# A change to a kernel

A Trainium2 kernel in raw Bass. Each change is traced through the code before it is run; then its result is given, and at the end why.

## The inputs

From the reference program:

~~~python
kernel_name = 'mk_conv_preact_d2_conv_nchw256_r2_5adcac'
_drawn_inputs = setup_inputs
def setup_inputs(seed: int=0):
    np.random.seed(seed)
    _w = jnp.asarray
    def _rec_inputs():
        import jax
        import jax.numpy as jnp
        _gk = jax.random.key(seed)
        x = -0.0003929 + 0.9999 * jax.random.normal(jax.random.fold_in(_gk, 1), (16, 128, 32, 32), jnp.float32)
        return x
    x = _rec_inputs()
    def _L0_conv_setup():
        import jax, jax.numpy as jnp
        import numpy as np
        from jax import lax
        BN_EPS = 1e-05
        key = jax.random.key(seed)
        ks = jax.random.split(key, 4)
        B, C1, H, W = (16, 128, 32, 32)
        E, C2, K = (4, 128, 3)
        x = jax.random.normal(ks[0], (B, C1, H, W), dtype=jnp.float32)
        w_route = jax.random.normal(ks[1], (E, C1), dtype=jnp.float32) * 0.02
        b_route = jnp.zeros((E,), dtype=jnp.float32)
        w_experts = jax.random.normal(ks[2], (E, C2, C1, K, K), dtype=jnp.float32) * 0.02
        bn_gamma = jnp.ones((C2,), dtype=jnp.float32)
        bn_beta = jnp.zeros((C2,), dtype=jnp.float32)
        bn_mean = jnp.zeros((C2,), dtype=jnp.float32)
        bn_var = jnp.ones((C2,), dtype=jnp.float32)
        return {'x': x, 'w_route': w_route, 'b_route': b_route, 'w_experts': w_experts, 'bn_gamma': bn_gamma, 'bn_beta': bn_beta, 'bn_mean': bn_mean, 'bn_var': bn_var}
    _L0_conv_all = _L0_conv_setup()
    _L0_conv_in = {k: v for k, v in _L0_conv_all.items() if k in ('w_route', 'b_route', 'w_experts', 'bn_gamma', 'bn_beta', 'bn_mean', 'bn_var')}
    del _L0_conv_all
    def _L1_conv_setup():
        import jax, jax.numpy as jnp
        import numpy as np
        key = jax.random.key(seed)
        kx, kw = jax.random.split(key)
        x = jax.random.normal(kx, (32, 128, 56, 56), dtype=jnp.float32)
        W = jax.random.normal(kw, (128, 128, 3, 3), dtype=jnp.float32)
        return {'x': x, 'W': W}
    _L1_conv_all = _L1_conv_setup()
    _L1_conv_in = {k: v for k, v in _L1_conv_all.items() if k in ('W',)}
    del _L1_conv_all
    return {'x': x, 'L0_conv_w_route': _L0_conv_in['w_route'], 'L0_conv_b_route': _L0_conv_in['b_route'], 'L0_conv_w_experts': _L0_conv_in['w_experts'], 'L0_conv_bn_gamma': _L0_conv_in['bn_gamma'], 'L0_conv_bn_beta': _L0_conv_in['bn_beta'], 'L0_conv_bn_mean': _L0_conv_in['bn_mean'], 'L0_conv_bn_var': _L0_conv_in['bn_var'], 'L1_conv_W': _L1_conv_in['W']}
def setup_inputs(seed=0):
    import zlib
    import numpy as np
    out = dict(_drawn_inputs(seed))
    spreads = {'L0_conv_b_route': (0.0, 0.381),
     'L0_conv_bn_gamma': (1.0, 0.2),
     'L0_conv_bn_beta': (0.0, 0.1),
     'L0_conv_bn_mean': (0.0, 0.1),
     'L0_conv_bn_var': (1.0, 0.2)}
    factors = {'L0_conv_w_route': 52.774}
    for name, (base, spread) in spreads.items():
        noise = np.random.default_rng([zlib.crc32(name.encode()), seed]).standard_normal(out[name].shape)
        drawn = base * np.exp(spread * noise) if base else spread * noise
        out[name] = jnp.asarray(drawn.astype(out[name].dtype))
    for name, factor in factors.items():
        out[name] = (out[name] * factor).astype(out[name].dtype)
    return out
~~~

## The kernel

This version passes the check below. Parts that the changes do not touch are left out, as marked.

~~~python
from contextlib import ExitStack
import numpy as np
import concourse.bass as bass
from concourse import mybir
F32 = mybir.dt.float32
F16 = mybir.dt.float16
I32 = mybir.dt.int32
ALU = mybir.AluOpType
ACT = mybir.ActivationFunctionType
B, C, H, W = 16, 128, 32, 32
E, K = 4, 3
HW = H * W
GSIZE = 4
PH = H + 2
KCO = K * C
BANK = 512
GN_EPS = 1e-5
BN_EPS = 1e-5
ACT_SCALE = 256.0
TILES, TROWS = H // 4, 4
POINTS = 6
M1, M2, P1, P2, P0, PINF = range(POINTS)
INVERSE_SCALE = -1.0 / 6.0
K_ZERO, K_INF = -1.5, -6.0
P1_SUM = 6.0
G0, G2, G1 = 0, 1, 2
KX_ORDER = (1, 0, 2)
KX_PLACE = {kx: n for n, kx in enumerate(KX_ORDER)}
DIRECT_PARTS = ((G1, 0, 1), (G1, 1, 3), (G0, 0, 3), (G2, 0, 3))
SLOT_ROW = {G0: 0, G1: 1, G2: 2}
TAP_ORDER = (4, 3, 5, 1, 0, 2, 7, 6, 8)
MID, IN = 0, 1
LAG = 3
CHAINS = B + LAG
LATE = 1
LAST_TILES = 6
LAST_ROWS = LAST_TILES * TROWS
LAST_REST = H - LAST_ROWS + 1
LAST_SCALE = 64.0
RING = 3
QUARTERS = 4
WARM = (40, 8, 15, 26)
FIRST_MIX = tuple((p, x) for p in range(4) for x in (1, 2, 3))
P_GAMMA, P_BETA, P_MEAN, P_VAR, P_WROUTE, P_BROUTE, P_COLS = 0, 1, 2, 3, 4, 8, 12
def build(nc, x, w_experts, w_sign, params, out):
# ... lines 46 to 49 left out
    with ExitStack() as ctx:
        def sb(name, shape, dt=F32):
            return ctx.enter_context(nc.sbuf_tensor(name, shape, dt))
        def psum(name, shape):
            return ctx.enter_context(nc.psum_tensor(name, shape, F32))
        def sem(name):
            return ctx.enter_context(nc.semaphore(name))
        X = sb("X", [C, B, PH, W])
        we = sb("we", [C, K, K, E, C])
        U = [sb(f"U{p}", [C, K, KCO]) for p in range(RING)]
        UM = [sb(f"UM{p}", [C, 4, KCO]) for p in range(2)]
# ... lines 61 to 64 left out
        V = [sb(f"V{p}", [C, TILES, POINTS, W]) for p in range(2)]
# ... lines 66 to 129 left out
        pc = psum("pc", [C, 2, BANK])
# ... lines 131 to 153 left out
        var_mid_ready = sem("var_mid_ready")
        gnm_ready = sem("gnm_ready")
        base_ready = sem("base_ready")
        gdev2_ready = sem("gdev2_ready")
# ... lines 158 to 160 left out
        spread_ready = sem("spread_ready")
        gvar_ready = sem("gvar_ready")
        ve_ready = sem("ve_ready")
        rstd_ready = sem("rstd_ready")
# ... lines 165 to 175 left out
        xn_ready = sem("xn_ready")
        centre_ready = sem("centre_ready")
        pads_ready = sem("pads_ready")
        xn_top_ready = sem("xn_top_ready")
# ... lines 180 to 220 left out
        ND = 1
        DVE_RESIDUAL = (0, B - 1)
        def img(i):
            return X[:, i, 1:1 + H, :].rearrange("p h w -> p (h w)")
        def quarter(q):
            n = HW // QUARTERS
            return img(0)[:, q * n:(q + 1) * n]
        def flat(ap):
            return ap.rearrange("p a b -> p (a b)")
        def flat3(ap):
            return ap.rearrange("p t k w -> p (t k w)")
        def wait(eng, s, n):
            if n > 0:
                eng.wait_ge(s, n)
        def rank(t):
            return max(t - ND, 0)
        def mixes_before(t):
            return len(DIRECT_PARTS) * (E - 1) * min(t, ND) + (E - 1) * rank(t)
        def firsts_before(t):
            return len(DIRECT_PARTS) * min(t, ND) + rank(t)
        def kernel_part(u, part):
            slot, a, b = DIRECT_PARTS[part]
            return u[:, slot, a * C:b * C].rearrange("p (k n) -> p k n", k=b - a)
        def expert_part(e, part):
            slot, a, b = DIRECT_PARTS[part]
            return we[:, slot, a:b, e, :]
        def expert(e):
            return we[:].rearrange("p g k e n -> p (g k) e n")[:, :, e, :]
        def nine(u):
            return u[:].rearrange("p g (k n) -> p (g k) n", k=K)
        def tap_weights(row, kx):
            return row[:, KX_PLACE[kx] * C:(KX_PLACE[kx] + 1) * C]
        def direct_bank(i):
            return (pc, pd)[i + 2 - ND]
        def cols(c):
            return (IN if c < LAG else MID), (2 if c < B else 1)
        def small_bank(c):
            return pc[:, c - 1, :] if c in (1, 2) else ps[:]
        def in_one(c):
            return LAG <= c < CHAINS - 1
        def nm(c, k):
            return stats[:, c, k:k + 1]
        def spread(c, k):
            return stats[:, c, 3 - k:4 - k]
        def gstats(c, a, b, step=1):
            return small_bank(c)[:, 256 + 4 * c + a:256 + 4 * c + b:step]
        def gnm(c, k):
            return gstats(c, k, k + 1)
        def gvar(c, k):
            return gstats(c, 3 - k, 4 - k)
        def gnm_chain(c):
            return c + 1 if c < LAG else LAG + 1
        def logits(c):
            return flat3(pa[:])[:, 0:E] if c == 0 else small_bank(c)[:, 128 + E * c:128 + E * (c + 1)]
        def dma_added_before(i):
            return sum(1 for j in range(i % 2, i, 2) if j not in DVE_RESIDUAL)
        def h_before(i):
            return sum(1 for j in DVE_RESIDUAL if j < i)
        def wait_h(eng, i):
            if i == B - 1:
                eng.wait_ge(h_ready, h_before(i) + 2)
            elif i in DVE_RESIDUAL:
                eng.wait_ge(h_ready, h_before(i) + 1)
            else:
                eng.wait_ge(added[i % 2], 16 * (dma_added_before(i) + 1))
        def silus(i):
            return i + 1 + (i == B - 1)
        def his(i):
            return i + 2
        def plane(part, i):
            return part[i % 2][:, 0:HW].rearrange("p (h w) -> p h w", w=W)
        def last_points(part):
            n = LAST_TILES * POINTS * W
            return part[(B - 1) % 2][:, 0:n].rearrange("p (t k w) -> p t k w", k=POINTS, w=W)
        def last_rest(part):
            n = LAST_TILES * POINTS * W
            return part[(B - 1) % 2][:, n:n + LAST_REST * W].rearrange("p (h w) -> p h w", w=W)
        def columns_to(c):
            return sum(cols(k)[1] - cols(k)[0] for k in range(1, c + 1))
        def mixed_to(part, x):
            return FIRST_MIX.index((part, x)) + 1
        def reach(k, first, last, size):
            return max(first, 1 - k), min(last, size + 1 - k)
# ... lines 304 to 306 left out
            def load(i):
                sp.dma_start(img(i), x_v[i, :, :]).then_inc(x_loaded[i], 16)
            def load_part(part):
                slot, a, b = DIRECT_PARTS[part]
                sp.dma_start(we[:, slot, a:b, :, :], w_experts[:, SLOT_ROW[slot], a:b, :, :]) \
                  .then_inc(we_loaded[part], 16)
# ... lines 313 to 328 left out
                sp.dma_start(out_v[i, :, :], img(i)).then_inc(h_stored[i], 16)
            sp.wait_ge(out_ready, 2)
            sp.dma_start(out_v[B - 1, :, 0:LAST_ROWS * W], img(B - 1)[:, 0:LAST_ROWS * W]).then_inc(stored, 16)
            sp.wait_ge(stored, 32)
            for p in range(2):
                sp.wait_ge(out_added[p], 16 * ((B - LATE + 1 - p) // 2))
        @block.gpsimd
        def _(pool):
            g = nc.gpsimd
            def power(c):
                a, b = cols(c)
                if c == 0:
                    pool.wait_ge(first_ve_ready, 1)
                else:
                    pool.wait_ge(ve_ready, c)
                g.tensor_tensor(rstd[:, c, a:b], ve[:, c, a:b], nhalf[:, a:b], ALU.pow).then_inc(rstd_ready, 1)
            def residual(i):
                pool.wait_ge(silu_ready, silus(i))
                g.dma_start(img(i), flat3(y[i % 2][:]), accum_op=ALU.add).then_inc(added[i % 2], 16)
            def add_output(i):
                pool.wait_ge(h_stored[i], 16)
                pool.wait_ge(evacuated, i + 1)
                g.dma_start(out_v[i, :, :], ev[i % 2][:], accum_op=ALU.add).then_inc(out_added[i % 2], 16)
            g.memset(nhalf[:], -0.5).then_inc(zeroed, 1)
            g.memset(ones16[:], 1.0).then_inc(zeroed, 1)
            g.memset(ones[:], 1.0).then_inc(zeroed, 1)
            g.memset(epsilon[:, 0:1], GN_EPS / ACT_SCALE ** 2).then_inc(zeroed, 1)
            g.iota(gdist[:], [[GSIZE, C // GSIZE], [0, GSIZE]], base=0, channel_multiplier=-1) \
             .then_inc(gdist_ready, 1)
            g.memset(xn[:, 0:PH:PH - 1, :], 0.0).then_inc(zeroed, 1)
            g.memset(epsilon[:, 1:2], GN_EPS / LAST_SCALE ** 2).then_inc(zeroed, 1)
            pool.wait_ge(gmat_ready, 1)
            g.iota(gdist[:], [[1, C]], base=0, channel_multiplier=-1).then_inc(gdist_ready, 1)
            pool.wait_ge(zeroed, 1)
            pool.wait_ge(bn_ve_ready, 1)
            g.tensor_tensor(bn_rs[:], bn_ve[:], nhalf[:, 0:1], ALU.pow).then_inc(bn_rs_ready, 1)
            for c in range(LAG):
                power(c)
            for t in range(ND):
                if t not in DVE_RESIDUAL:
                    residual(t)
            for t in range(1, B + 1):
                power(t + LAG - 1)
                if 0 <= t - 2 < B - LATE:
                    add_output(t - 2)
                if ND <= t < B and t not in DVE_RESIDUAL:
                    residual(t)
        @block.tensor
        def _(pe):
            mm_ = nc.tensor.matmul
            def warm(products):
                for n in range(products):
                    mm_(pd[:, 0, 0:C], ones16[:], ones16[:], start=True, stop=True)
            def first_group_mean():
                pe.wait_ge(agg_ready, 1)
                mm_(gnm(0, IN), gneg[:], agg[0][:, 0:1], start=True, stop=True).then_inc(gnm_ready, 1)
            def wait_bank(c):
                if c > 2:
                    wait(pe, nbias_mid_ready, c - LAG)
                    pe.wait_ge(nbias_in_ready, 1)
                    pe.wait_ge(centre_ready, 2 * (min(c, B) - 1))
                    pe.wait_ge(dev_ready, min(c, B) - 1)
                    pe.wait_ge(th_ready, min(c, B))
            def group_mean(c):
                k = cols(c)[0]
                if k == IN:
                    pe.wait_ge(nm_in_ready, c + 1)
                else:
                    pe.wait_ge(nm_mid_ready, c - LAG + 1)
                wait_bank(c)
                mm_(gnm(c, k), gmat[:], nm(c, k), start=True, stop=True).then_inc(gnm_ready, 1)
            def group_var(c):
                k = cols(c)[0]
                if c == 0:
                    pe.wait_ge(first_spread_ready, 1)
                else:
                    pe.wait_ge(spread_ready, columns_to(c))
                data = first_spread_col[:] if c == 0 else spread(c, k)
                mm_(gvar(c, k), gmat[:], data, start=True, stop=True).then_inc(gvar_ready, 1)
            def group_stats(c):
                if c < B:
                    pe.wait_ge(nm_in_ready, c + 1)
                pe.wait_ge(nm_mid_ready, c - LAG + 1)
                pe.wait_ge(spread_ready, columns_to(c))
                wait_bank(c)
                step = 1 if c < B else 3
                mm_(gstats(c, 0, 4, step), gmat[:], stats[:, c, 0:4:step], start=True, stop=True).then_inc(gvar_ready, 1)
            def route_logits(i):
                pe.wait_ge(pooled_ready, i + 1)
                mm_(logits(i), ones[:], pooled[:, i, :], start=True, stop=True).then_inc(logits_ready, 1)
            def direct_part(i, part, half, some=slice(None)):
                slot, a, b = DIRECT_PARTS[part]
                taps = KX_ORDER[a:b]
                ky = SLOT_ROW[slot]
                last = part == len(DIRECT_PARTS) - 1
                if half == 0:
                    pe.wait_ge(xn_top_ready, 1)
                else:
                    pe.wait_ge(xn_ready, 1)
                pe.wait_ge(mixed, mixed_to(part, E - 1))
                r0, r1 = reach(ky, half * (H // 2), (half + 1) * (H // 2), H)
                rows = direct_bank(i)[:, half, :].rearrange("p (h w) -> p h w", w=W)
                for kx in taps[some]:
                    c0, c1 = reach(kx, 0, W, W)
                    mm = mm_(rows[:, r0 - half * (H // 2):r1 - half * (H // 2), c0:c1],
                             tap_weights(U[i % RING][:, slot, :], kx),
                             xn[:, r0 + ky:r1 + ky, c0 + kx - 1:c1 + kx - 1],
                             start=(part == 0), stop=(last and kx == taps[-1]))
                if last and kx == taps[-1]:
                    mm.then_inc(direct_ready, 1)
            def point(t, bank, j, k, weights):
                for n, kx in enumerate(KX_ORDER):
                    c0, c1 = reach(kx, 0, W, W)
                    mm = mm_(bank[:, :, j, c0:c1], tap_weights(weights, kx),
                             V[t % 2][:, :, k, c0 + kx - 1:c1 + kx - 1], start=(n == 0), stop=(n == K - 1))
                return mm
            def minus_points(t):
                r = rank(t)
                pe.wait_ge(v_ready, 5 * r + 2)
                wait(pe, minus_ready, r)
                for j, k in enumerate((M1, M2)):
                    pe.wait_ge(kernel_ready, 4 * r + k + 1)
                    mm = point(t, pb, j, k, UM[t % 2][:, k, :])
                mm.then_inc(m_ready, 1)
            def plus_points(t):
                r = rank(t)
                pe.wait_ge(v_ready, 5 * r + 4)
                wait(pe, sums_ready, 2 * r)
                for j, k in enumerate((P1, P2)):
                    pe.wait_ge(kernel_ready, 4 * r + k + 1)
                    mm = point(t, pa, j, k, UM[t % 2][:, k, :])
                mm.then_inc(m_ready, 1)
            def end_points(t):
                r = rank(t)
                pe.wait_ge(v_ready, 5 * r + 5)
                wait(pe, y_ready, 4 * r)
                for j, (k, slot) in enumerate(((P0, G0), (PINF, G2))):
                    mm = point(t, pe_, j, k, U[t % RING][:, slot, :])
                mm.then_inc(m_ready, 1)
            def product(i, part, tap, first, last):
                ky, kx = tap // K, tap % K
                r0, r1 = reach(ky, first // W, last // W, H)
                c0, c1 = reach(kx, 0, W, W)
                rows = pc[:, first // BANK, 0:last - first].rearrange("p (h w) -> p h w", w=W)
                mm = mm_(rows[:, r0 - first // W:r1 - first // W, c0:c1], ws[:, tap * C:(tap + 1) * C],
                         plane((hi, lo)[part], i)[:, r0 + ky - 1:r1 + ky - 1, c0 + kx - 1:c1 + kx - 1],
                         start=(part == 0 and tap == TAP_ORDER[0]), stop=(part == 1 and tap == TAP_ORDER[-1]))
                if part == 1 and tap == TAP_ORDER[-1]:
                    mm.then_inc(conv_ready, 1)
            def sign_half(i, part, half, taps=TAP_ORDER):
                if part == 0:
                    pe.wait_ge(hi_ready, 1 if i == half == 0 else his(i))
                    if half == 0:
                        wait(pe, evacuated, min(i, B - LATE))
                else:
                    pe.wait_ge(lo_ready, i + 1)
                for tap in taps:
                    product(i, part, tap, half * BANK, (half + 1) * BANK)
            def last_pair(part, n):
                r = rank(B)
                bank, points = ((pb, (M1, M2)), (pa, (P1, P2)), (pe_, (P0, PINF)))[n]
                if part == 0:
                    pe.wait_ge(last_hi_ready, n + 1)
                    if n == 0:
                        pe.wait_ge(sign_points_ready, 4)
                        pe.wait_ge(minus_ready, r)
                    elif n == 1:
                        pe.wait_ge(sums_ready, 2 * r)
                    else:
                        pe.wait_ge(y_ready, 4 * r + 2)
                else:
                    pe.wait_ge(last_lo_ready, n + 1)
                for j, k in enumerate(points):
                    weights = ws[:, (k - P0) * 2 * KCO:((k - P0) * 2 + 1) * KCO] if k >= P0 else wpoint[:, k, :]
                    for m, kx in enumerate(KX_ORDER):
                        c0, c1 = reach(kx, 0, W, W)
                        mm = mm_(bank[:, 0:LAST_TILES, j, c0:c1], weights[:, kx * C:(kx + 1) * C],
                                 last_points((hi, lo)[part])[:, :, k, c0 + kx - 1:c1 + kx - 1],
                                 start=(part == j == m == 0), stop=(part == j == 1 and m == K - 1))
                if part == 1:
                    mm.then_inc(last_m_ready, 1)
            def last_residual():
                pe.wait_ge(silu_ready, 1)
                pe.wait_ge(eye_ready, 1)
                pe.wait_ge(h_ready, h_before(B - 1) + 2)
                mm_(pd[:, 0, 0:(H - LAST_ROWS) * W], eye[:], img(B - 1)[:, LAST_ROWS * W:HW], start=True, stop=False)
            def last_direct(part):
                (pe.wait_ge(last_hi_ready, 4) if part == 0 else pe.wait_ge(last_lo_ready, 4))
                rows = pd[:, 0, 0:(H - LAST_ROWS) * W].rearrange("p (h w) -> p h w", w=W)
                for tap in TAP_ORDER:
                    ky, kx = tap // K, tap % K
                    r0, r1 = reach(ky, LAST_ROWS, H, H)
                    c0, c1 = reach(kx, 0, W, W)
                    first = r0 + ky - 1 - (LAST_ROWS - 1)
                    mm = mm_(rows[:, r0 - LAST_ROWS:r1 - LAST_ROWS, c0:c1], ws[:, tap * C:(tap + 1) * C],
                             last_rest((hi, lo)[part])[:, first:first + r1 - r0, c0 + kx - 1:c1 + kx - 1],
                             start=False, stop=(part == 1 and tap == TAP_ORDER[-1]))
                if part == 1:
                    mm.then_inc(last_m_ready, 1)
            def sign_conv_last():
                for n in range(2):
                    last_pair(0, n)
                    last_pair(1, n)
                last_direct(0)
                last_direct(1)
                last_pair(0, 2)
                last_pair(1, 2)
            pe.wait_ge(zeroed, 2)
            warm(WARM[0])
            pe.wait_ge(zeroed, 3)
            pe.wait_ge(gmat_ready, 2)
            first_group_mean()
            warm(WARM[1])
            group_var(0)
            warm(WARM[2])
            route_logits(0)
            warm(WARM[3])
            direct_part(0, 0, 0)
            direct_part(0, 0, 1)
            direct_part(0, 1, 0)
            group_mean(1)
            direct_part(0, 1, 1, slice(0, 1))
            group_var(1)
            direct_part(0, 1, 1, slice(1, 2))
            direct_part(0, 2, 0, slice(0, 2))
            route_logits(1)
            direct_part(0, 2, 0, slice(2, 3))
            group_mean(2)
            direct_part(0, 2, 1)
            direct_part(0, 3, 0, slice(0, 1))
            group_var(2)
            direct_part(0, 3, 0, slice(1, 3))
            direct_part(0, 3, 1, slice(0, 1))
            route_logits(2)
            direct_part(0, 3, 1, slice(1, 3))
            for t in range(1, B + 1):
                c = t + LAG - 1
                if t < B:
                    minus_points(t)
                    if t > 1:
                        group_stats(c)
                        sign_half(t - 2, 1, 1, TAP_ORDER[-1:])
                    plus_points(t)
                    if t == 1:
                        group_stats(c)
                    end_points(t)
                if t == 1:
                    pe.wait_ge(ws_ready, 1)
                if t == B:
                    sign_conv_last()
                elif t == B - 1:
                    sign_half(t - 1, 0, 0)
                    sign_half(t - 1, 0, 1, TAP_ORDER[:5])
                    group_mean(c + 1)
                    sign_half(t - 1, 0, 1, TAP_ORDER[5:])
                    sign_half(t - 1, 1, 0, TAP_ORDER[:5])
                    last_residual()
                    group_var(c + 1)
                    sign_half(t - 1, 1, 0, TAP_ORDER[5:])
                    sign_half(t - 1, 1, 1)
                else:
                    sign_half(t - 1, 0, 0)
                    sign_half(t - 1, 0, 1)
                    if c < B:
                        route_logits(c)
                    sign_half(t - 1, 1, 0)
                    sign_half(t - 1, 1, 1, TAP_ORDER[:-1])
        @block.scalar
        def _(act):
            activation = nc.scalar.activation
            def mean_in(i):
                act.wait_ge(x_loaded[i], 16)
                wait(act, nm_in_ready, i)
                activation(junk["mean"][:], img(i), ACT.Identity, scale=-1.0 / HW,
                           accum_out=nm(i, IN)).then_inc(nm_in_ready, 1)
            def var_in(i):
                act.wait_ge(nm_in_ready, i + 1)
                wait(act, var_in_ready, i)
                activation(junk["var"][:], img(i), ACT.Square, bias=nm(i, IN),
                           accum_out=var[:, i, IN:IN + 1]).then_inc(var_in_ready, 1)
            def mean_mid(i):
                c = i + LAG
                act.wait_ge(silu_ready, silus(i))
                activation(nm(c, MID), ysum[:, i:i + 1], ACT.Identity, bias=nm(i, IN),
                           scale=-1.0 / HW).then_inc(nm_mid_ready, 1)
            def var_mid(i):
                c = i + LAG
                wait_h(act, i)
                act.wait_ge(nm_mid_ready, i + 1)
                wait(act, var_mid_ready, i)
                activation(junk["mid"][:], img(i), ACT.Square, bias=nm(c, MID),
                           accum_out=var[:, c, MID:MID + 1]).then_inc(var_mid_ready, 1)
            def last_mean():
                i, c = B - 1, CHAINS - 1
                act.wait_ge(silu_ready, silus(i) - 1)
                activation(last_nm[:], ysum[:, i:i + 1], ACT.Identity, bias=nm(i, IN),
                           scale=-1.0 / HW).then_inc(last_nm_ready, 1)
                act.wait_ge(silu_ready, silus(i))
                act.wait_ge(last_nm_ready, 1)
                activation(nm(c, MID), last_ysum[:], ACT.Identity, bias=last_nm[:, 0:1],
                           scale=-1.0 / HW).then_inc(nm_mid_ready, 1)
            def last_variance():
                i, c = B - 1, CHAINS - 1
                act.wait_ge(nm_mid_ready, i + 1)
                for half in range(2):
                    act.wait_ge(h_ready, h_before(i) + half + 1)
                    wait(act, var_mid_ready, i + half)
                    activation(junk["mid"][:, 0:BANK], img(i)[:, half * BANK:(half + 1) * BANK], ACT.Square,
                               bias=nm(c, MID),
                               accum_out=(var[:, c, MID:MID + 1], last_var[:])[half]).then_inc(var_mid_ready, 1)
                    if half == 0:
                        squares(c)
                        act.wait_ge(dev2_ready, c)
                        act.wait_ge(var_mid_ready, i + 1)
                        activation(last_spread[:], dev2[:, c, MID:MID + 1], ACT.Identity, bias=var[:, c, MID:MID + 1],
                                   scale=float(HW)).then_inc(last_spread_ready, 1)
                act.wait_ge(last_spread_ready, 1)
                act.wait_ge(var_mid_ready, i + 2)
                activation(spread(c, MID), last_spread[:], ACT.Identity,
                           bias=last_var[:, 0:1]).then_inc(spread_ready, 1)
            def squares(c):
                a, b = cols(c)
                if not in_one(c):
                    act.wait_ge(gnm_ready, gnm_chain(c))
                if c == CHAINS - 1:
                    act.wait_ge(last_gm_ready, 1)
                if b > IN:
                    act.wait_ge(nm_in_ready, c + 1)
                if a == MID:
                    act.wait_ge(nm_mid_ready, c - LAG + 1)
                if in_one(c):
                    act.wait_ge(base_ready, 1)
                    activation(dev2[:, c, a:b], stats[:, c, a:b], ACT.Square, bias=base[:, 0:1]).then_inc(dev2_ready, 1)
                else:
                    activation(dev2[:, c, a:b], gnm(c, a), ACT.Square, bias=nm(c, a),
                               scale=-1.0).then_inc(dev2_ready, 1)
            def add_variance(c, k):
                act.wait_ge(dev2_ready, c)
                if k == IN:
                    act.wait_ge(var_in_ready, c + 1)
                else:
                    act.wait_ge(var_mid_ready, c - LAG + 1)
                activation(spread(c, k), dev2[:, c, k:k + 1], ACT.Identity, bias=var[:, c, k:k + 1],
                           scale=float(HW)).then_inc(spread_ready, 1)
            def deviation(c):
                if c < B:
                    act.wait_ge(nm_in_ready, c + 1)
                    activation(dev[:, c:c + 1], gnm(c, IN), ACT.Identity, bias=nm(c, IN), scale=-1.0) \
                        .then_inc(dev_ready, 1)
            def deviations(c):
                squares(c)
                deviation(c)
                add_variance(c, IN)
            def variance(c):
                k = cols(c)[0]
                last = c == CHAINS - 1
                act.wait_ge(gvar_ready, c + 1)
                activation(ve[:, c, k:k + 1], gvar(c, k), ACT.Identity, bias=epsilon[:, last:last + 1],
                           scale=1.0 / (HW * (LAST_SCALE if last else ACT_SCALE) ** 2)).then_inc(ve_ready, 1)
            def variances(c):
                a, b = cols(c)
                act.wait_ge(gvar_ready, c + 1)
                activation(gdev2[:, c, a:b], gstats(c, a, b), ACT.Square, bias=base[:, 0:1]).then_inc(gdev2_ready, 1)
                act.wait_ge(gdev2_ready, c - LAG + 1)
                activation(less[:, c, a:b], gdev2[:, c, a:b], ACT.Identity, bias=epsilon[:, 0:1],
                           scale=-1.0 / ACT_SCALE ** 2).then_inc(less_ready, 1)
                act.wait_ge(less_ready, c - LAG + 1)
                for k in range(a, b):
                    op = activation(ve[:, c, k:k + 1], gvar(c, k), ACT.Identity, bias=less[:, c, k:k + 1],
                                    scale=1.0 / (HW * ACT_SCALE ** 2))
                op.then_inc(ve_ready, 1)
            def bias(c, k):
                act.wait_ge(rstd_ready, c + 1)
                activation(nbias[:, c, k:k + 1], gnm(c, k), ACT.Copy,
                           scale=rstd[:, c, k:k + 1]).then_inc((nbias_mid_ready, nbias_in_ready)[k], 1)
            def pooled_plane(i):
                act.wait_ge(dev_ready, i)
                act.wait_ge(rstd_ready, i + 1)
                activation(zr[:, i:i + 1], dev[:, i:i + 1], ACT.Copy, scale=rstd[:, i, IN:IN + 1]) \
                    .then_inc(zr_ready, 1)
            def centring(i):
                act.wait_ge(gvar_ready, i + 1)
                for n, factor in enumerate((1.0, P1_SUM)):
                    activation(centre[:, i, n:n + 1], gnm(i, IN), ACT.Copy, scale=-factor).then_inc(centre_ready, 1)
            def pads(i):
                act.wait_ge(centre_ready, 2 * i)
                activation(X[:, i, 0:PH:PH - 1, :], ones[:, 0:2 * W].rearrange("p (a w) -> p a w", a=2), ACT.Copy,
                           scale=centre[:, i, 0:1]).then_inc(pads_ready, 1)
            def normalise_rows(i, first, last):
                act.wait_ge(nbias_in_ready, i + 1)
                activation(xn[:, 1 + first:1 + last, :],
                           img(i).rearrange("p (h w) -> p h w", h=H)[:, first:last, :], ACT.Identity,
                           bias=nbias[:, i, IN:IN + 1], scale=rstd[:, i, IN:IN + 1]).then_inc(xn_ready, 1)
            def routing(i):
                act.wait_ge(logits_ready, i + 1)
                activation(th[:, i, :], logits(i), ACT.Tanh, scale=0.5).then_inc(th_ready, 1)
                act.wait_ge(th_ready, i + 1)
                if i < ND:
                    activation(route[:, i, :], th[:, i, :], ACT.Copy, bias=0.5, scale=0.5).then_inc(route_ready, 1)
                else:
                    act.wait_ge(rstd_ready, i + 1)
                    activation(route[:, i, :], th[:, i, :], ACT.Identity, bias=rstd[:, i, IN:IN + 1],
                               scale=rstd[:, i, IN:IN + 1]).then_inc(route_ready, 1)
            def mix(i):
                act.wait_ge(route_ready, i + 1)
                if i - RING >= ND:
                    act.wait_ge(m_ready, 3 * (rank(i - RING) + 1))
                elif i - RING >= 0:
                    act.wait_ge(direct_ready, 2 * (i - RING + 1))
                for part in range(len(DIRECT_PARTS)):
                    act.wait_ge(we_loaded[part], 16)
                activation(nine(U[i % RING]), expert(0), ACT.Copy,
                           scale=route[:, i, 0:1]).then_inc(mix_first, 1)
            def mix_first_part(i, part):
                act.wait_ge(route_ready, i + 1)
                act.wait_ge(we_loaded[part], 16)
                activation(kernel_part(U[i % RING], part), expert_part(0, part), ACT.Copy,
                           scale=route[:, i, 0:1]).then_inc(mix_first, 1)
            def sign_weights():
                act.wait_ge(ws_loaded, 16)
                activation(ws[:], ws_raw[:], ACT.Sign).then_inc(ws_ready, 1)
            def copy_minus(t):
                r = rank(t)
                act.wait_ge(m_ready, 3 * r + 1)
                wait(act, sums_ready, 2 * r)
                activation(minus[:], flat3(pb[:]), ACT.Copy).then_inc(minus_ready, 1)
            def silu(i):
                if i == 0:
                    act.wait_ge(bn_ready, 5)
                if i < ND:
                    act.wait_ge(direct_ready, 2 * (i + 1))
                    activation(flat3(y[i % 2][:]), flat(direct_bank(i)[:]), ACT.Silu, bias=bn_shift[:, 0:1],
                               scale=bn_direct[:, 0:1], accum_out=ysum[:, i:i + 1]).then_inc(silu_ready, 1)
                elif i < B - 1:
                    act.wait_ge(y_ready, 4 * (rank(i) + 1))
                    activation(flat3(y[i % 2][:]), flat3(y[i % 2][:]), ACT.Silu, bias=bn_shift[:, 0:1],
                               scale=bn_tiles[:, 0:1], accum_out=ysum[:, i:i + 1]).then_inc(silu_ready, 1)
                else:
                    for half in range(2):
                        act.wait_ge(y_ready, 4 * rank(i) + 4 + 2 * half)
                        part = flat3(y[i % 2][:, half * (TILES // 2):(half + 1) * (TILES // 2), :, :])
                        activation(part, part, ACT.Silu, bias=bn_shift[:, 0:1], scale=bn_tiles[:, 0:1],
                                   accum_out=(ysum[:, i:i + 1], last_ysum[:])[half]).then_inc(silu_ready, 1)
            def split_hi(i):
                c = i + LAG
                act.wait_ge(nbias_mid_ready, i + 1)
                if i >= 2:
                    act.wait_ge(conv_ready, 2 * (i - 1))
                for first, last in ((0, H // 2 + 1), (H // 2 + 1, H)) if i == 0 else ((0, H),):
                    activation(plane(hi, i)[:, first:last, :], img(i).rearrange("p (h w) -> p h w", h=H)[:, first:last, :],
                               ACT.Identity, bias=nbias[:, c, MID:MID + 1], scale=rstd[:, c, MID:MID + 1]) \
                        .then_inc(hi_ready, 1)
            def split_hn(i):
                c = i + LAG
                wait(act, lo_ready, i)
                activation(hn[:], img(i), ACT.Identity, bias=nbias[:, c, MID:MID + 1],
                           scale=rstd[:, c, MID:MID + 1]).then_inc(hn_ready, 1)
            def last_hi():
                c = CHAINS - 1
                act.wait_ge(rstd_ready, c + 1)
                act.wait_ge(conv_ready, 2 * (B - 2))
                for n, k in enumerate((M1, P1, P0)):
                    act.wait_ge(last_v_ready, (2, 4, 5)[n])
                    activation(last_points(hi)[:, :, k:k + 2, :], V[0][:, 0:LAST_TILES, k:k + 2, :], ACT.Copy,
                               scale=rstd[:, c, MID:MID + 1]).then_inc(last_hi_ready, 1)
                activation(last_rest(hi), xn[:, LAST_ROWS:H + 1, :], ACT.Copy,
                           scale=rstd[:, c, MID:MID + 1]).then_inc(last_hi_ready, 1)
            def last_copy_minus():
                act.wait_ge(last_m_ready, 1)
                act.wait_ge(sums_ready, 2 * rank(B))
                activation(minus[:, 0:LAST_TILES * 2 * W], flat3(pb[:])[:, 0:LAST_TILES * 2 * W],
                           ACT.Copy).then_inc(last_minus_ready, 1)
            def last_direct_out():
                act.wait_ge(last_m_ready, 3)
                activation(last_out, pd[:, 0, 0:(H - LAST_ROWS) * W], ACT.Copy,
                           scale=1.0 / LAST_SCALE).then_inc(last_out_ready, 1)
                act.wait_ge(last_out_ready, 1)
                act.dma_start(out_v[B - 1, :, LAST_ROWS * W:HW], last_out).then_inc(stored, 16)
            def evacuate(i):
                act.wait_ge(conv_ready, 2 * (i + 1))
                if i >= 2:
                    act.wait_ge(out_added[i % 2], 16 * (i // 2))
                activation(ev[i % 2][:], flat(pc[:]), ACT.Copy, scale=1.0 / ACT_SCALE).then_inc(evacuated, 1)
            for q in (1, 3):
                act.dma_start(quarter(q), x_quarters[0, q, :, :]).then_inc(x_quarter_loaded[q], 16)
            act.wait_ge(zeroed, 1)
            activation(warm_out[:], nhalf[:, 0:1], ACT.Silu)
            act.wait_ge(zeroed, 6)
            bias(0, IN)
            routing(0)
            mix_first_part(0, 0)
            normalise_rows(0, H // 2 + 1, H)
            mix_first_part(0, 1)
            mean_in(1)
            mix_first_part(0, 2)
            var_in(1)
            deviations(1)
            mix_first_part(0, 3)
            variance(1)
            centring(1)
            pooled_plane(1)
            pads(1)
            mean_in(2)
            routing(1)
            mix(1)
            var_in(2)
            deviations(2)
            mean_in(3)
            variance(2)
            centring(2)
            pooled_plane(2)
            pads(2)
            var_in(3)
            routing(2)
            mix(2)
            silu(0)
            mean_mid(0)
            squares(LAG)
            add_variance(LAG, IN)
            sign_weights()
            var_mid(0)
            add_variance(LAG, MID)
            copy_minus(1)
            for t in range(1, B):
                c = t + LAG - 1
                if t > 1:
                    var_mid(t - 1)
                    add_variance(c, MID)
                variances(c)
                if t > 1:
                    copy_minus(t)
                    evacuate(t - 2)
                deviation(c)
                if c < B:
                    centring(c)
                    pads(c)
                bias(c, MID)
                split_hi(t - 1)
                if c < B:
                    pooled_plane(c)
                split_hn(t - 1)
                if t == 1:
                    silu(t)
                    mean_mid(t)
                if t > 1:
                    silu(t)
                if 1 < t < B - 1:
                    mean_mid(t)
                if c + 1 < B:
                    mean_in(c + 1)
                if c + 1 < B:
                    var_in(c + 1)
                if c + 1 < CHAINS - 1:
                    squares(c + 1)
                if c + 1 < B:
                    add_variance(c + 1, IN)
                if c < B:
                    routing(c)
                    mix(c)
            last_mean()
            last_variance()
            variance(CHAINS - 1)
            last_hi()
            evacuate(B - 2)
            last_copy_minus()
            last_direct_out()
        @block.vector
        def _(dve):
            v = nc.vector
            def group_matrix():
                dve.wait_ge(gdist_ready, 1)
                v.tensor_scalar(gge[:], gdist[:], -float(GSIZE - 1), 1.0 / GSIZE, ALU.is_ge, ALU.mult) \
                 .then_inc(gge_ready, 1)
                dve.wait_ge(gge_ready, 1)
                v.scalar_tensor_tensor(out=gmat[:], in0=gdist[:], scalar=0.0, in1=gge[:], op0=ALU.is_le,
                                       op1=ALU.mult).then_inc(gmat_ready, 1)
                dve.wait_ge(gmat_ready, 1)
                v.tensor_scalar(gneg[:], gmat[:], -1.0, None, ALU.mult).then_inc(gmat_ready, 1)
            def parameters():
                dve.wait_ge(prm_loaded, 16)
                v.tensor_scalar(bn_ve[:], prm[:, P_VAR:P_VAR + 1], BN_EPS, None, ALU.add).then_inc(bn_ve_ready, 1)
                v.tensor_scalar(bshare[:], prm[:, P_BROUTE:P_BROUTE + E], 1.0 / C, None, ALU.mult) \
                 .then_inc(route_prm_ready, 1)
                v.tensor_scalar(wroute[:], prm[:, P_WROUTE:P_WROUTE + E], -1.0 / ACT_SCALE, None, ALU.mult) \
                 .then_inc(route_prm_ready, 1)
            def bn_factor():
                dve.wait_ge(bn_rs_ready, 1)
                v.tensor_tensor(bn_full[:], bn_rs[:], prm[:, P_GAMMA:P_GAMMA + 1], ALU.mult).then_inc(bn_ready, 1)
            def bn_scales():
                dve.wait_ge(bn_ready, 1)
                v.tensor_tensor(bn_mscale[:], bn_full[:], prm[:, P_MEAN:P_MEAN + 1], ALU.mult).then_inc(bn_ready, 1)
                v.tensor_scalar(bn_direct[:], bn_full[:], 1.0 / ACT_SCALE, None, ALU.mult).then_inc(bn_ready, 1)
                v.tensor_scalar(bn_tiles[:], bn_full[:], 0.5 * INVERSE_SCALE / ACT_SCALE, None, ALU.mult) \
                 .then_inc(bn_ready, 1)
            def bn_offset():
                dve.wait_ge(bn_ready, 2)
                v.tensor_tensor(bn_shift[:], prm[:, P_BETA:P_BETA + 1], bn_mscale[:], ALU.subtract) \
                 .then_inc(bn_ready, 1)
            def part_stats(i, n):
                size = HW // parts[i].shape[1]
                v.bn_stats(parts[i][:, n, :], img(i)[:, n * size:(n + 1) * size]).then_inc(parts_ready, 1)
            def aggregate(i):
                dve.wait_ge(parts_ready, QUARTERS + 2 * i)
                v.bn_aggr(agg[i][:], parts[i][:]).then_inc(agg_ready, 1)
            def columns(i):
                dve.wait_ge(agg_ready, i + 1)
                v.tensor_scalar(nm(i, IN), agg[i][:, 0:1], -1.0, None, ALU.mult).then_inc(nm_in_ready, 1)
                v.tensor_scalar(var[:, i, IN:IN + 1], agg[i][:, 1:2], float(HW), None, ALU.mult) \
                 .then_inc(var_in_ready, 1)
            def first_spread():
                dve.wait_ge(gnm_ready, 1)
                v.tensor_scalar(first_d[:], gnm(0, IN), agg[0][:, 0:1], None, ALU.add) \
                 .then_inc(first_d_ready, 1)
                dve.wait_ge(first_d_ready, 1)
                v.scalar_tensor_tensor(out=first_spread_col[:], in0=first_d[:], scalar=first_d[:, 0:1],
                                       in1=agg[0][:, 1:2], op0=ALU.mult, op1=ALU.add).then_inc(first_spread_ready, 1)
            def first_routes():
                dve.wait_ge(route_prm_ready, 2)
                v.tensor_scalar(first_dev[:], wroute[:], first_d[:, 0:1], -1.0, ALU.mult, ALU.mult) \
                 .then_inc(first_dev_ready, 1)
                v.tensor_scalar(base[:], agg[0][:, 0:1], first_d[:, 0:1], None, ALU.subtract).then_inc(base_ready, 1)
            def first_variance():
                dve.wait_ge(gvar_ready, 1)
                v.tensor_scalar(ve[:, 0, IN:IN + 1], gvar(0, IN), 1.0 / ACT_SCALE ** 2,
                                GN_EPS / ACT_SCALE ** 2, ALU.mult, ALU.add).then_inc(first_ve_ready, 1)
            def first_pooled():
                dve.wait_ge(first_dev_ready, 1)
                dve.wait_ge(rstd_ready, 1)
                v.scalar_tensor_tensor(out=pooled[:, 0, :], in0=first_dev[:], scalar=rstd[:, 0, IN:IN + 1],
                                       in1=bshare[:], op0=ALU.mult, op1=ALU.add).then_inc(pooled_ready, 1)
            def top_rows():
                dve.wait_ge(nbias_in_ready, 1)
                dve.wait_ge(zeroed, 5)
                last = H // 2 + 1
                v.tensor_scalar(xn[:, 1:1 + last, :], img(0).rearrange("p (h w) -> p h w", h=H)[:, 0:last, :],
                                rstd[:, 0, IN:IN + 1], nbias[:, 0, IN:IN + 1], ALU.mult, ALU.add) \
                 .then_inc(xn_top_ready, 1)
            def pool_routes(c):
                if c < B:
                    dve.wait_ge(zr_ready, c)
                    v.scalar_tensor_tensor(out=pooled[:, c, :], in0=wroute[:], scalar=zr[:, c:c + 1], in1=bshare[:],
                                           op0=ALU.mult, op1=ALU.add).then_inc(pooled_ready, 1)
            def mix_part(part, e):
                if e == 1:
                    dve.wait_ge(mix_first, part + 1)
                else:
                    dve.wait_ge(mixed, mixed_to(part, e - 1))
                u = kernel_part(U[0], part)
                v.scalar_tensor_tensor(out=u, in0=expert_part(e, part), scalar=route[:, 0, e:e + 1],
                                       in1=u, op0=ALU.mult, op1=ALU.add).then_inc(mixed, 1)
            def mix(i, e):
                if i < ND or i >= B:
                    return
                if e == 1:
                    dve.wait_ge(mix_first, firsts_before(i) + 1)
                else:
                    dve.wait_ge(mixed, mixes_before(i) + e - 1)
                v.scalar_tensor_tensor(out=nine(U[i % RING]), in0=expert(e), scalar=route[:, i, e:e + 1],
                                       in1=nine(U[i % RING]), op0=ALU.mult, op1=ALU.add).then_inc(mixed, 1)
            def even_rows(i):
                if i < ND or i >= B:
                    return
                u = U[i % RING]
                dve.wait_ge(mixed, mixes_before(i + 1))
                v.tensor_tensor(even[:, 0, :], u[:, G0, :], u[:, G2, :], ALU.add).then_inc(even_ready, 1)
                v.scalar_tensor_tensor(out=even[:, 1, :], in0=u[:, G2, :], scalar=4.0, in1=u[:, G0, :],
                                       op0=ALU.mult, op1=ALU.add).then_inc(even_ready, 1)
# ... lines 996 to 1006 left out
            def all_rows(i):
                if i < ND or i >= B:
                    return
                dve.wait_ge(x_loaded[i], 16)
                dve.wait_ge(pads_ready, rank(i) + 1)
                v.scalar_tensor_tensor(out=flat3(e_rows[:]), in0=flat(X[:, i, 0:H, :]), scalar=-4.0,
                                       in1=flat(X[:, i, 2:2 + H, :]), op0=ALU.mult, op1=ALU.add) \
                 .then_inc(e_ready, 1)
            def inner_rows(i):
                if i < ND or i >= B:
                    return
                rows = lambda first: X[:, i, first:first + H, :].rearrange("p (t k) w -> p t (k w)", k=TROWS)
                v.tensor_tensor(f_rows[:].rearrange("p t k w -> p t (k w)"), rows(2)[:, :, W:3 * W],
                                rows(0)[:, :, W:3 * W], ALU.subtract).then_inc(f_ready, 1)
# ... lines 1021 to 1030 left out
            def transform_plus(i):
                if i < ND or i >= B:
                    return
                vi = V[i % 2]
                v.scalar_tensor_tensor(out=vi[:, :, P1, :], in0=e_rows[:, :, 2, :], scalar=centre[:, i, 1:2],
                                       in1=e_rows[:, :, 1, :], op0=ALU.add, op1=ALU.add).then_inc(v_ready, 1)
                v.scalar_tensor_tensor(out=vi[:, :, P2, :], in0=f_rows[:, :, 0, :], scalar=2.0,
                                       in1=f_rows[:, :, 1, :], op0=ALU.mult, op1=ALU.add).then_inc(v_ready, 1)
            def transform_ends(i):
                if i < ND or i >= B:
                    return
                vi = V[i % 2]
                er = e_rows[:].rearrange("p t k w -> p t (k w)")
                v.tensor_tensor(vi[:].rearrange("p t k w -> p t (k w)")[:, :, P0 * W:(PINF + 1) * W],
                                er[:, :, 2 * W:4 * W], er[:, :, 0:2 * W], ALU.subtract).then_inc(v_ready, 1)
            def inverse_sums(t):
                r = rank(t)
                dve.wait_ge(minus_ready, r + 1)
                dve.wait_ge(m_ready, 3 * r + 2)
                v.tensor_tensor(flat3(sums[:]), flat3(pa[:]), minus[:], ALU.add).then_inc(sums_ready, 1)
                v.tensor_tensor(flat3(diffs[:]), flat3(pa[:]), minus[:], ALU.subtract).then_inc(sums_ready, 1)
# ... lines 1052 to 1076 left out
            def residual(i):
                dve.wait_ge(silu_ready, silus(i))
                v.tensor_tensor(img(i), flat3(y[i % 2][:]), img(i), ALU.add).then_inc(h_ready, 1)
            def residual_last():
                i = B - 1
                for half in range(2):
                    dve.wait_ge(silu_ready, silus(i) - 1 + half)
                    part = img(i)[:, half * BANK:(half + 1) * BANK]
                    rows = flat3(y[i % 2][:, half * (TILES // 2):(half + 1) * (TILES // 2), :, :])
                    v.tensor_tensor(part, rows, part, ALU.add).then_inc(h_ready, 1)
            def low_part(i):
                dve.wait_ge(hn_ready, i + 1)
                dve.wait_ge(hi_ready, his(i))
                if i >= 2:
                    dve.wait_ge(conv_ready, 2 * (i - 1))
                v.tensor_tensor(lo[i % 2][:, 0:HW], hn[:], hi[i % 2][:, 0:HW], ALU.subtract).then_inc(lo_ready, 1)
# ... lines 1093 to 1108 left out
            def centre_last():
                i, c = B - 1, CHAINS - 1
                dve.wait_ge(gnm_ready, gnm_chain(c))
                v.tensor_scalar(last_gm[:], gnm(c, MID), 1.0, None, ALU.mult).then_inc(last_gm_ready, 1)
                dve.wait_ge(last_gm_ready, 1)
                dve.wait_ge(h_ready, h_before(i) + 2)
                v.tensor_scalar(xn[:, 1:1 + H, :], img(i).rearrange("p (h w) -> p h w", h=H), last_gm[:, 0:1], None,
                                ALU.add).then_inc(centred, 1)
# ... lines 1117 to 1218 left out
            for t in range(1, B):
# ... lines 1220 to 1233 left out
                if t == 1:
                    mix(t + 1, 1)
                pool_routes(t + LAG - 1)
                low_part(t - 1)
                mix(t + 1, 2)
# ... lines 1239 to 1249 left out
def kernel(x, L0_conv_w_route, L0_conv_b_route, L0_conv_w_experts, L0_conv_bn_gamma, L0_conv_bn_beta,
# ... lines 1251 to 1263 left out
    args = [nc.dram_tensor(n, a.shape, mybir.dt.from_np(a.dtype), kind="ExternalInput").ap() for n, a in arrays.items()]
    out = nc.dram_tensor("out", (B, C, H, W), F32, kind="ExternalOutput").ap()
# ... lines 1266 to 1269 left out
~~~

## The check

Each version is built for the chip and then run in the instruction-level simulator with its race detector on. The run must end, and the outputs must be finite and agree with the reference within bounds. A version can fail by a data race, a semaphore race, a deadlock, NaN or inf, wrong values, a read of memory that it has not written, or a refusal by the build. The simulator fills memory that was never written with NaN and refuses most reads of bytes that still belong to an earlier tile.

## Change 1, to the kernel above

~~~diff
--- before.py
+++ after.py
@@ -403,6 +403,8 @@
                     pe.wait_ge(first_spread_ready, 1)
                 else:
                     pe.wait_ge(spread_ready, columns_to(c))
+                    if c < LAG:
+                        pe.wait_ge(centre_ready, 2 * c)
                 data = first_spread_col[:] if c == 0 else spread(c, k)
                 mm_(gvar(c, k), gmat[:], data, start=True, stop=True).then_inc(gvar_ready, 1)
             def group_stats(c):
@@ -545,14 +547,15 @@
             warm(WARM[3])
             direct_part(0, 0, 0)
             direct_part(0, 0, 1)
-            direct_part(0, 1, 0)
+            direct_part(0, 1, 0, slice(0, 1))
             group_mean(1)
+            direct_part(0, 1, 0, slice(1, 2))
             direct_part(0, 1, 1, slice(0, 1))
             group_var(1)
             direct_part(0, 1, 1, slice(1, 2))
-            direct_part(0, 2, 0, slice(0, 2))
+            direct_part(0, 2, 0, slice(0, 1))
             route_logits(1)
-            direct_part(0, 2, 0, slice(2, 3))
+            direct_part(0, 2, 0, slice(1, 3))
             group_mean(2)
             direct_part(0, 2, 1)
             direct_part(0, 3, 0, slice(0, 1))
@@ -707,7 +710,10 @@
                 activation(zr[:, i:i + 1], dev[:, i:i + 1], ACT.Copy, scale=rstd[:, i, IN:IN + 1]) \
                     .then_inc(zr_ready, 1)
             def centring(i):
-                act.wait_ge(gvar_ready, i + 1)
+                if in_one(i):
+                    act.wait_ge(gvar_ready, i + 1)
+                else:
+                    act.wait_ge(gnm_ready, gnm_chain(i))
                 for n, factor in enumerate((1.0, P1_SUM)):
                     activation(centre[:, i, n:n + 1], gnm(i, IN), ACT.Copy, scale=-factor).then_inc(centre_ready, 1)
             def pads(i):
@@ -823,21 +829,21 @@
             mix_first_part(0, 2)
             var_in(1)
             deviations(1)
+            centring(1)
             mix_first_part(0, 3)
+            pads(1)
             variance(1)
-            centring(1)
             pooled_plane(1)
-            pads(1)
             mean_in(2)
             routing(1)
             mix(1)
             var_in(2)
             deviations(2)
+            centring(2)
             mean_in(3)
+            pads(2)
             variance(2)
-            centring(2)
             pooled_plane(2)
-            pads(2)
             var_in(3)
             routing(2)
             mix(2)
~~~

### Trace

1. The diff, hunk by hunk.
 - `group_var`: for c = 1, 2 the PE gains a wait `centre_ready >= 2*c` before writing `gvar(c, IN)` in `pc[:, c-1, :]`.
 - PE prologue: `direct_part(0, 1, 0)` is split into slices 0:1 and 1:2 around `group_mean(1)`. `direct_part(0, 2, 0)` is split at 1 instead of 2 around `route_logits(1)`.
 - `centring`: for chains outside `in_one`, the wait changes from `gvar_ready` to `gnm_ready >= gnm_chain(i)`.
 - ACT prologue: `centring(1)` moves before `mix_first_part(0, 3)` and `pads(1)` before `variance(1)`. `centring(2)` moves before `mean_in(3)` and `pads(2)` before `variance(2)`.

2. Values in the new `centring` wait. `in_one(c)` is true for c = 3..17, so only `centring(1)` and `centring(2)` take the new branch. The calls in the loop have c = 3..15 and keep `gvar_ready >= i+1`. `gnm_ready` goes to 1 at `first_group_mean`, 2 at `group_mean(1)`, and 3 at `group_mean(2)`. `gnm_chain(1)` = 2 and `gnm_chain(2)` = 3. Each wait therefore names the matmul that wrote the column `gnm(i, IN)`. No PE increment from another chain can satisfy it early, since the PE alone raises this semaphore and its matmuls complete in program order, as the Trainium skill's TensorE page states.

3. Can the PE write the bank while ACT still reads it? `gnm(1, IN)` is column 256+4+1 = 261 of `pc` bank 0, and `gvar(1, IN)` is column 262 of the same bank. Different columns do not help: the Trainium skill's PSUM page makes two engines on the same bank and quadrant a collision. The old order read `gnm` after `gvar_ready`, hence after the PE write. The new order reads it before, and `spread_ready >= 1` comes from `add_variance(1, IN)`, which precedes `centring(1)`, so it would not cover these reads. The added line `pe.wait_ge(centre_ready, 2 * c)` does. `centring(1)` makes two increments, reaching 2, and `centring(2)` reaches 4. Both copies of each chain are complete before `group_var(c)` starts.

4. Other writers of these banks during the reads. `direct_bank(0)` is `(pc, pd)[1]` = `pd`, and `warm` also writes `pd`. So the direct convolution never touches `pc` in the prologue. `route_logits(1)` writes bank 0 column 132 onwards, and sits behind `group_var(1)` and `pooled_ready >= 2`, which needs `zr_ready`, `rstd_ready >= 2` and therefore `variance(1)`'s read. Chain 2 uses bank 1: `group_mean(2)` writes it before the reads and `route_logits(2)` follows the same way. Chain 3 goes to `ps`, with `centre_ready >= 4` from `wait_bank(3)`. The first `pc` write by the sign convolution waits `hi_ready >= 1`, from `split_hi(0)`, later on ACT than both centrings and `routing(2)`, and after `group_stats(3)`'s wait for `centre_ready >= 4`.

5. Does `start=True` in `group_var` harm the earlier `gnm`? It clears bits over the bank, not data, and nothing accumulates there. ACT reads of `gnm(1)` now all precede it anyway. Closed.

6. Deadlock through the new PE wait? Trace chain 1. The PE needs `mixed >= 6` for part 1 (`mixed_to(1, 3)` = 6), then `nm_in_ready >= 2`. ACT's share of both, `mix_first_part(0, 0)` and `mix_first_part(0, 1)` for DVE's `mix_part`, which raises `mixed`, and `mean_in(1)`, is issued before it waits on any `gnm_ready` value of chain 1. `direct_part(0, 0, 1)` needs `xn_ready`, from `normalise_rows`, also earlier. `group_mean(1)` raises `gnm_ready` to 2; ACT passes `squares(1)`, `deviation(1)`, `add_variance(1, IN)`, and `centring(1)` asks for the same 2 that `squares(1)` already had. `centre_ready` reaches 2.
 Between the PE's `group_mean(1)` and `group_var(1)` stand two single-tap slices needing only `mixed >= 6` and `xn` ready. `group_var(1)` proceeds, and ACT's `variance(1)` follows. `mix_first_part(0, 3)` waits on the route and the load only.

7. Chain 2. The PE passes `direct_part(0, 2, 0, slice(0, 1))` with `mixed >= 9`; ACT issued `mix_first_part(0, 2)` before `var_in(1)`. `route_logits(1)` needs `pooled_ready >= 2`, and `pooled_plane(1)` on ACT waits only for `dev_ready >= 1` and `rstd_ready >= 2`. The slice 1:3 asks for nothing new. `group_mean(2)` needs `mean_in(2)`, which ACT issues before `routing(1)`. `centring(2)` wants `gnm_ready >= 3`, already required by `squares(2)`. The PE then has `direct_part(0, 2, 1)` and one tap of part 3, needing `mixed >= 12`; `mix_first_part(0, 3)` was issued well before, and `mix(1)` does not stand in front of it. `group_var(2)` needs `centre_ready >= 4`, produced right after `deviations(2)`. No cycle. The DVE order in the prologue is left out, but `mix_first_part(0, 3)`, which feeds DVE and now stands behind `centring(1)`, meets there only the `gnm_ready >= 2` that `squares(1)` already had, and `variance(1)` stands behind `gvar_ready >= 2` as before.

8. Are all taps still issued once? Part 1 has taps `KX_ORDER[1:3]` = (0, 2); slices 0:1 and 1:2 cover both. Part 2 has (1, 0, 2); 0:1 and 1:3 cover three. `start` is set only in part 0, a tap over the full width and rows for ky = 1, issued first in each `pd` half. Intervening `group_mean(1)` and `route_logits(1)` write `pc`, so their `start=True` clears no bits of the open groups in `pd`. The `stop` flag and `direct_ready` belong to part 3, untouched.

9. `pads(i)` earlier: who writes its operands? It waits `centre_ready >= 2*i`, which covers `centre[:, i, 0:1]`. `ones` is covered by ACT's `zeroed >= 6`. It writes rows 0 and 33 of `X[:, i]`, while the load and statistics touch rows 1..32 only. DVE's `all_rows(1)` waits `pads_ready >= 1` and `x_loaded[1]`.

10. Does the earlier `pads_ready` drop an ordering that someone needed? Moved behind it are only `variance(i)`, with `pooled_plane(i)` remaining later. `mean_in(2)` still follows `pads(1)`, and `mean_in(3)` still precedes `pads(2)`, so scratch writes keep their side. `transform_plus(1)` reads `centre[:, 1, 1:2]` after `all_rows`; `pads(1)` waited for both increments, so the second column is complete too. Allocations in lines 66 to 129 are left out, so an aliasing buffer cannot be examined there; no printed line shows one.

11. `group_var(CHAINS - 1)` has c = 18, so the new wait is skipped, and `group_var(0)` takes the other branch. No wait for a centring that never happens.

12. Weighing. No printed line yields a fault. The riskiest new access is ACT's early read of `gnm(1, IN)` in `pc` bank 0 against the PE's `gvar` matmul into that bank; `pe.wait_ge(centre_ready, 2 * c)` closes it. The likely course is a run that ends with correct values, with slight doubt left for the omitted DVE prologue.

Verdict before the run: it passes the check (chance of passing: 94 in 100).

### Result

The version passed the check. It also gave the right result on a Trainium2 chip.

## Why change 1 passed

A near version failed with a data race:

~~~text
PsumBankConflict: PSUM bank conflict (core 0): PE WRITE(pc) and the earlier Activation READ(pc) both use PSUM bank 3, partitions 0-31, and nothing orders them: the earlier instruction is Activation instruction #18 and engine PE is only synchronized with Activation instructions through #15.
Prior Instruction I-1731 : ACT Activation out=[dt.float32@centre_set+3:[[32, 128], [1, 1]]] in=[dt.float32@pc_set+261:[[1024, 128], [1, 1]], 0, -6, 0] func=ActivationFunctionType.Copy  update:S[centre_ready]++1
[cut]
~~~

From that version to this one:

~~~diff
--- before.py
+++ after.py
@@ -404,4 +404,6 @@
                 else:
                     pe.wait_ge(spread_ready, columns_to(c))
+                    if c < LAG:
+                        pe.wait_ge(centre_ready, 2 * c)
                 data = first_spread_col[:] if c == 0 else spread(c, k)
                 mm_(gvar(c, k), gmat[:], data, start=True, stop=True).then_inc(gvar_ready, 1)
@@ -828,6 +830,6 @@
             var_in(1)
             deviations(1)
+            centring(1)
             mix_first_part(0, 3)
-            centring(1)
             pads(1)
             variance(1)
@@ -838,6 +840,6 @@
             var_in(2)
             deviations(2)
+            centring(2)
             mean_in(3)
-            centring(2)
             pads(2)
             variance(2)
~~~

The change moves `centring(1)` and `centring(2)` onto `gnm_ready`, so ACT may read `gnm(i, IN)` in `pc` before `group_var(i)` writes `gvar(i, IN)` in the same bank. In the kernel before the change, `centring` waited `gvar_ready >= i + 1`. The reads then came after that PE write.

The new order needs a reverse edge. `pe.wait_ge(centre_ready, 2 * c)` supplies it: 2 for chain 1 and 4 for chain 2, after both copies.

The near version lacked that wait. Its message shows the ACT read at `pc_set+261`, which is `gnm(1, IN)`. The output is `centre_set+3` with factor -6, the second copy of `centring(1)`. PE was synchronized with ACT only through #15, likely `add_variance(1, IN)`, while the read was #18. The PE instruction is cut off; it is likely the `gvar(1, IN)` matmul at column 262. Moving `centring` ahead of `mix_first_part(0, 3)` alone would still leave its copies after the increment of `spread_ready` (not run).

The deciding rule is in the message and the Trainium skill's PSUM page: two engines on one bank and quadrant must be ordered, even at different columns. There is no cycle, because `squares(i)` already needs the same `gnm_ready` value.

The trace in hindsight. The forecast was right. Step 3 decided it: `spread_ready` does not cover the early reads, and the `centre_ready` wait does. Its columns 261 and 262 recount correctly, and the message shows 261. Step 10 has one false phrase, "`pooled_plane(i)` remaining later": before the change it preceded `pads(i)`, so it too moved behind it. Nothing printed depended on that order. Steps 7 and 10 left doubt over the omitted DVE prologue and the allocations; the pass and the correct chip result leave no sign of a fault there.

To carry over. When a PSUM read is moved from after to before another engine's write in the same bank, check that the writer is ordered after the last of those reads, for instance by waiting on a semaphore incremented by that read or by a later compute instruction on the reading engine. An increment from an earlier instruction on the reading engine does not cover them.
